# Schedule retuning of the fused pre-LN attention and FFN layer: placement of side work in the PE and ACT step loops, start steps of the post-attention groups, and issue steps of the K loads

A Trainium2 kernel in raw Bass, reviewed for correctness before it was run.

## The reference

~~~python
import numpy as np
import jax
import jax.numpy as jnp
def _softmax(x, axis=-1):
    return jax.nn.softmax(x, axis=axis)
def _gelu(x):
    return jax.nn.gelu(x, approximate=True)
def _silu(x):
    return jax.nn.silu(x)
def _sigmoid(x):
    return jax.nn.sigmoid(x)
def _layernorm(x, axis=-1, eps=1e-05):
    m = jnp.mean(x, axis=axis, keepdims=True)
    v = jnp.var(x, axis=axis, keepdims=True)
    return (x - m) / jnp.sqrt(v + eps)
def _scatter_add(tgt, idx, src, axis=0):
    return tgt.at[idx].add(src)
def _segment_sum(src, seg, n):
    return jax.ops.segment_sum(src, seg, n)
kernel_name = 'mk_seq_preln_d1_jaxref_r8_7f64cf'
def setup_inputs(seed: int=0):
    np.random.seed(seed)
    _w = jnp.asarray
    def _L0_attn_setup():
        import jax, jax.numpy as jnp
        import numpy as np
        B, S, D, H = (2, 256, 256, 16)
        HD = D // H
        def _alibi_slopes(num_heads):
            ratio = 2.0 ** (-8.0 / num_heads)
            return ratio ** jnp.arange(1, num_heads + 1, dtype=jnp.float32)
        key = jax.random.key(seed)
        ks = jax.random.split(key, 9)
        sd = 1.0 / np.sqrt(D)
        inp = {'x': jax.random.normal(ks[0], (B, S, D), dtype=jnp.float32)}
        for i, name in enumerate(['Wq', 'Wk', 'Wv', 'Wo']):
            inp[name] = jax.random.normal(ks[1 + i], (D, D), dtype=jnp.float32) * sd
        for i, name in enumerate(['bq', 'bk', 'bv', 'bo']):
            inp[name] = jax.random.normal(ks[5 + i], (D,), dtype=jnp.float32) * 0.02
        return inp
    _L0_attn_in = _L0_attn_setup()
    def _L0_ffn_setup():
        import jax, jax.numpy as jnp
        import numpy as np
        EPS = 1e-08
        def _quantize(w):
            gamma = jnp.mean(jnp.abs(w))
            return jnp.clip(jnp.round(w / (gamma + EPS)), -1.0, 1.0)
        def _bitlinear(x, w):
            return jnp.matmul(x, _quantize(w).T)
        key = jax.random.key(seed)
        k1, k2, k3, k4 = jax.random.split(key, 4)
        d, h = (256, 704)
        x = jax.random.normal(k1, (4, 256, d), dtype=jnp.float32)
        w1 = jax.random.normal(k2, (h, d), dtype=jnp.float32)
        w2 = jax.random.normal(k3, (h, d), dtype=jnp.float32)
        w3 = jax.random.normal(k4, (d, h), dtype=jnp.float32)
        return {'x': x, 'w1': w1, 'w2': w2, 'w3': w3}
    _L0_ffn_in = _L0_ffn_setup()
    _d = {'L0_attn_x': _L0_attn_in['x'], 'L0_attn_Wq': _L0_attn_in['Wq'], 'L0_attn_bq': _L0_attn_in['bq'], 'L0_attn_Wk': _L0_attn_in['Wk'], 'L0_attn_bk': _L0_attn_in['bk'], 'L0_attn_Wv': _L0_attn_in['Wv'], 'L0_attn_bv': _L0_attn_in['bv'], 'L0_attn_Wo': _L0_attn_in['Wo'], 'L0_attn_bo': _L0_attn_in['bo'], 'L0_ffn_w1': _L0_ffn_in['w1'], 'L0_ffn_w2': _L0_ffn_in['w2'], 'L0_ffn_w3': _L0_ffn_in['w3']}
    _x0 = _d['L0_attn_x']
    _d['L0_attn_x'] = jax.random.normal(jax.random.fold_in(jax.random.key(seed), 1), (1, 2048, 256), dtype=_x0.dtype)
    del _x0
    return _d
def reference(L0_attn_x, L0_attn_Wq, L0_attn_bq, L0_attn_Wk, L0_attn_bk, L0_attn_Wv, L0_attn_bv, L0_attn_Wo, L0_attn_bo, L0_ffn_w1, L0_ffn_w2, L0_ffn_w3):
    def _L0_attn_ref(x, Wq, bq, Wk, bk, Wv, bv, Wo, bo):
        import jax, jax.numpy as jnp
        import numpy as np
        B, S, D, H = (2, 256, 256, 16)
        HD = D // H
        def _alibi_slopes(num_heads):
            ratio = 2.0 ** (-8.0 / num_heads)
            return ratio ** jnp.arange(1, num_heads + 1, dtype=jnp.float32)
        b, s, d = x.shape
        def proj(W, bias):
            return (x @ W + bias).reshape(b, s, H, HD).transpose(0, 2, 1, 3)
        q, k, v = (proj(Wq, bq), proj(Wk, bk), proj(Wv, bv))
        scores = jnp.einsum('bhqd,bhkd->bhqk', q, k) / jnp.sqrt(jnp.float32(HD))
        distances = jnp.arange(1 - s, 1, dtype=jnp.float32)
        bias = _alibi_slopes(H)[None, :, None, None] * distances[None, None, None, :]
        scores = scores + bias
        causal = jnp.tril(jnp.ones((s, s), dtype=bool))[None, None]
        scores = jnp.where(causal, scores, jnp.finfo(scores.dtype).min)
        attn = jax.nn.softmax(scores, axis=-1)
        ctx = jnp.einsum('bhqk,bhkd->bhqd', attn, v)
        ctx = ctx.transpose(0, 2, 1, 3).reshape(b, s, d)
        return ctx @ Wo + bo
    def _L0_ffn_ref(x, w1, w2, w3):
        import jax, jax.numpy as jnp
        import numpy as np
        EPS = 1e-08
        def _quantize(w):
            gamma = jnp.mean(jnp.abs(w))
            return jnp.clip(jnp.round(w / (gamma + EPS)), -1.0, 1.0)
        def _bitlinear(x, w):
            return jnp.matmul(x, _quantize(w).T)
        x1 = _bitlinear(x, w1)
        x2 = _bitlinear(x, w2)
        hidden = jax.nn.sigmoid(x1) * x2
        return _bitlinear(hidden, w3)
    x = L0_attn_x
    x = x + _L0_attn_ref(_layernorm(x, axis=-1), L0_attn_Wq, L0_attn_bq, L0_attn_Wk, L0_attn_bk, L0_attn_Wv, L0_attn_bv, L0_attn_Wo, L0_attn_bo)
    x = x + _L0_ffn_ref(_layernorm(x, axis=-1), L0_ffn_w1, L0_ffn_w2, L0_ffn_w3)
    return x
_drawn_inputs = setup_inputs
def setup_inputs(seed=0):
    import zlib
    import numpy as np
    out = dict(_drawn_inputs(seed))
    spreads = {}
    factors = {'L0_attn_bq': 6.572, 'L0_attn_bk': 8.0}
    for name, (base, spread) in spreads.items():
        noise = np.random.default_rng([zlib.crc32(name.encode()), seed]).standard_normal(out[name].shape)
        drawn = base * np.exp(spread * noise) if base else spread * noise
        out[name] = jnp.asarray(drawn.astype(out[name].dtype))
    for name, factor in factors.items():
        out[name] = (out[name] * factor).astype(out[name].dtype)
    return out
~~~

## The kernel before

This version passed the check below.

Parts that the change does not touch are left out, as marked.

~~~python
import concourse.bass as bass
from concourse import mybir
from contextlib import ExitStack
def preln_layer(nc, x, Wq, bq, Wk, bk, Wv, bv, Wo, bo, w1, w2, w3, alibi, out):
    F32, F32R, BF16 = mybir.dt.float32, mybir.dt.float32r, mybir.dt.bfloat16
    ALU = mybir.AluOpType
    ACT = mybir.ActivationFunctionType
    AX = mybir.AxisListType
    _, T, D = x.shape
    FH = w1.shape[0]
    H = 16
    HD = D // H
    P = 128
    CH = 512
    NCH = T // CH
    TPC = CH // P
    G = 4
    NHG = H // G
    KT = D // P
    FT = (FH + P - 1) // P
    FROWS = [min(P, FH - i * P) for i in range(FT)]
    HALF = CH // 2
    EPS = 1e-5
    QEPS = 1e-8
    NEG = -3.0e38
    VW = HD + 1
    R_ALIBI = 4 * HD
    R_MAX = 96
    R_END = R_MAX + 2
    KSLOTS, QSLOTS, PSLOTS = 8, 3, 7
    SBANKS, MBANKS = 3, 3
    K_DMAS, Q_DMAS, PART_DMAS = 2, 3, 2 * (P // (G * HD))
    units = [(c, hg) for c in range(NCH) for hg in range(NHG)]
    NU = len(units)
    n_steps = [TPC * (c + 1) for c, _ in units]
    first_step = [sum(n_steps[:u]) for u in range(NU + 1)]
    NS = first_step[NU]
    phase0 = [first_step[c * NHG] for c in range(NCH)] + [NS]
    steps = [(u, j) for u in range(NU) for j in range(n_steps[u])]
    piece0 = [sum(units[v][0] + 1 for v in range(u)) for u in range(NU + 1)]
    pieces = [(u, i) for u in range(NU) for i in range(units[u][0] + 1)]
    def n_turns(u):
        return G * TPC * (units[u][0] + 1)
    def turn_of(u, k):
        return k // (G * TPC), k // TPC % G, k % TPC
    def swap_step(u):
        v = u - 1
        return first_step[u] - (3 if n_steps[v] > TPC else 2)
    LOADS_AT, TURNS_AT = 7, 9
    def turns_start(u):
        s0 = swap_step(u - 1) if u >= 2 else 0
        c, hg = units[u]
        return max(s0, phase0[c - 1] + TURNS_AT) if hg == 0 and c >= 1 else s0
    def pre_groups(c):
        return ([("xT", c, k) for k in range(KT)] + [(w, c, m) for m in range(KT) for w in "kq"]
                + [("v", c, i) for i in range(TPC // 2)])
    weight_groups = [("w", i, k) for i in range(3) for k in range(2)]
    def post_groups(c):
        up = [[("up", c, h, m) for m in range(FT)] for h in range(2)]
        if c == NCH - 1:
            return ([("wo", c, 0), ("wo", c, 1), ("x2T", c, 0)] + up[0][:2] + [("x2T", c, 1)] + up[0][2:]
                    + up[1][:2] + [("down", c, 0)] + up[1][2:] + [("down", c, 1)])
        return ([("wo", c, 0), ("wo", c, 1), None, None, ("x2T", c, 0)] + up[0]
                + [("x2T", c, 1), ("down", c, 0)] + up[1] + [None, None, ("down", c, 1)])
    POST_AT = [None, 8, 8, 42]
    late = [("up", NCH - 2, 1, FT - 2), ("up", NCH - 2, 1, FT - 1), ("down", NCH - 2, 1)]
    side = [None] * NS
    for c in range(NCH):
        lst = pre_groups(c + 1) if c + 1 < NCH else []
        if c == 0:
            lst = lst[4:] + [None] * 3
        lst = lst + (weight_groups if c == 0 else [None] * (POST_AT[c] - len(lst)) + post_groups(c - 1))
        for i, g in enumerate(lst):
            if g and g not in late:
                side[phase0[c] + i] = g
    LN_AT = {0: 10, 1: 20, 2: -9, 3: -9}
    TERN_STEPS = range(0, 6)
    SIDE_COST = {"xT": (0.9, 0), "k": (1.7, 0), "q": (1.7, 0), "v": (1.7, 0.6), "w": (0.4, 0), "wo": (1.7, 1.4),
                 "x2T": (0.4, 0.6), "up": (0.9, 0.4), "down": (2.6, 0.6)}
    STEP_COST = 0.9, 1.8
    def turn_weight(u, k):
        i, h, t = turn_of(u, k)
        return 0.1 + 0.5 * (1 if i < units[u][0] else (t + 1) / TPC)
    def vector_room(s):
        c, ph = units[steps[s][0]][0], s - phase0[units[steps[s][0]][0]]
        cost = SIDE_COST.get(side[s] and side[s][0], (0, 0))
        u, j = steps[s]
        live = min(1, 1 - (j - TPC * c) / TPC)
        room = STEP_COST[0] + STEP_COST[1] * live + cost[0] - cost[1]
        if s in TERN_STEPS:
            room -= 1.5
        if c >= 1 and ph == POST_AT[c] + 3 or ph in (LN_AT[c], LN_AT[c] + 2):
            room -= 1.3
        if c >= 1 and ph in (4, 7):
            room -= 0.8
        return max(room, 0.3)
    step_turns = [[] for _ in range(NS)]
    step_swap = [None] * NS
    for u in range(1, NU):
        a, b = turns_start(u), swap_step(u)
        room = [vector_room(s) for s in range(a, b)]
        weight = [turn_weight(u, k) for k in range(n_turns(u))]
        s, done = a, 0.0
        for k in range(n_turns(u)):
            while (done + weight[k] / 2) / sum(weight) > sum(room[:s - a + 1]) / sum(room):
                s += 1
            step_turns[s].append((u, k))
            done += weight[k]
        step_swap[b] = u
    def turns_after(s, h):
        t = step_turns[s]
        return t[(len(t) * h + G - 1) // G:(len(t) * (h + 1) + G - 1) // G]
    bank_use = [("turn", 0, k) for k in range(n_turns(0))] + [("swap", 0)]
    for s in range(NS):
        bank_use += [("turn", *use) for use in step_turns[s]]
        bank_use += [("swap", step_swap[s])] if step_swap[s] else []
    use_no = {x: i for i, x in enumerate(bank_use)}
    turns_to = [0]
    for use in bank_use:
        turns_to.append(turns_to[-1] + (use[0] == "turn"))
    head_first, head_last = pre_groups(0) + pre_groups(1)[:2], [("gamma",)] + pre_groups(1)[2:4]
    head_groups = head_first + head_last
    post = post_groups(NCH - 1)
    tail_groups = [("ctxT",), late[0], ("ctxB",), late[1], *post[0:2], late[2], *post[2:]]
    order = head_groups + [g for g in side if g] + tail_groups
    number = {g: i for i, g in enumerate(order)}
    READS_LAST = {"gamma": "v", "ctxT": "v", "ctxB": "a", "xT": "a", "k": "a", "q": "a", "v": "v", "w": "a", "wo": "v",
                  "x2T": "v", "up": "v", "down": "v"}
    NHEAD, NTAIL0 = len(head_groups), len(order) - len(tail_groups)
# ... lines 130 to 144 left out
    parts = nc.dram_tensor("parts", (2, NCH, NHG, 2, HD, G, CH), F32, kind="Internal").ap()
    alibi_parts = nc.dram_tensor("alibi_parts", (2, H, T), F32, kind="Internal").ap()
    rden_dram = nc.dram_tensor("rden_dram", (NCH, H, CH), F32, kind="Internal").ap()
    ctx_dram = nc.dram_tensor("ctx_dram", (NCH, NHG, G, 32, CH), F32, kind="Internal").ap()
    es = ExitStack()
    with es:
        def sb(name, shape, dt=F32):
            return es.enter_context(nc.sbuf_tensor(name, shape, dt))
        def sem(name):
            return es.enter_context(nc.semaphore(name))
# ... lines 155 to 210 left out
        pS = es.enter_context(nc.psum_tensor("pS", [P, SBANKS, CH], F32))
        pO = es.enter_context(nc.psum_tensor("pO", [P, CH], F32))
        pM = es.enter_context(nc.psum_tensor("pM", [P, MBANKS, CH], F32))
        pW = es.enter_context(nc.psum_tensor("pW", [P, CH], F32))
# ... lines 215 to 275 left out
        def diag(u, j):
            return max(0, j - TPC * units[u][0]) * P
        def is_diag(u, j):
            return j >= TPC * units[u][0]
# ... lines 280 to 295 left out
        def _(sp):
# ... lines 297 to 323 left out
            def load_k(n):
                v, i = pieces[n]
                parts_there("k", i, units[v][1])
                if n >= KSLOTS:
                    pu, pi = pieces[n - KSLOTS]
                    sp.wait_ge(scores_ready, G * (first_step[pu] + TPC * pi + TPC))
                if n < KSLOTS:
                    sp.wait_ge(k_rows, n + 1)
# ... lines 332 to 338 left out
            def load_q(v):
                c, hg = units[v]
                parts_there("q", c, hg)
                if v >= QSLOTS:
                    sp.wait_ge(scores_ready, G * first_step[v - QSLOTS + 1])
                if v < QSLOTS:
                    sp.wait_ge(q_rows, v + 1)
# ... lines 346 to 370 left out
                n = den_rows(c)
                sp.dma_start(dens[0:n, :], by_head[0:n * H // P, HD, :].rearrange("h (i n) -> h i n", i=P // H))\
                    .then_inc(den_in, 16)
                for m in range(KT):
                    r, h0 = ctx_rows(c, m), m * P // HD
                    sp.dma_start(ctx_c[0:r, m, :], by_head[h0:h0 + r // HD, 0:HD, :])\
                        .then_inc(ctx_in, 16)
            def spread_rden(c):
                sp.wait_ge(rden_ok, c + 1)
                n = den_rows(c)
                sp.dma_start(rden_dram[c, 0:n * H // P, :].rearrange("h (i n) -> (h i) n", i=P // H), dens[0:n, :])\
                    .then_inc(rden_out, 16)
                sp.wait_ge(rden_out, 16 * (c + 1))
                if c >= 1:
                    need_side(sp, ("x2T", c - 1, 1))
                for m in range(KT):
                    r, h0 = ctx_rows(c, m), m * P // HD
                    rows = rden_dram[c, h0:h0 + r // HD, :].rearrange("h (a n) -> h a n", a=1)
                    sp.dma_start(den_c[0:r, m, :], rows.to_broadcast([r // HD, HD, CH])).then_inc(ctx_in, 16)
            def store_out(c, h):
                need_empty(sp, ("down", c, h))
                t0 = c * CH + h * HALF
                sp.dma_start(out[0, t0:t0 + HALF, :].rearrange("(t p) d -> p t d", p=P), fin)\
                    .then_inc(out_done, 16)
            load_x(0)
            sp.dma_start(al[:, 0, :], alibi).then_inc(al_in, 16)
            for dst, src in ((wk_s, Wk), (wq_s, Wq), (wv_s, Wv), (wo_s, Wo)):
                sp.dma_start(dst[:, :, :], src.rearrange("(k p) n -> p k n", p=P)).then_inc(w_in, 16)
            for dst, src in ((bq_raw, bq), (bias_k, bk)):
                sp.dma_start(dst[:, :], src.rearrange("(m p) -> p m", p=P), allow_slow_non_contiguous=True)\
                    .then_inc(w_in, 16)
            for dst, src in ((bv_b, bv), (bo_b, bo)):
                sp.dma_start(dst[:, :], src.rearrange("(a n) -> a n", a=1).to_broadcast([P, D]))\
                    .then_inc(w_in, 16)
            sp.wait_ge(pad_ok, 1)
            FF = (FT - 1) * P
            for i, w in enumerate((w1, w2)):
                sp.dma_start(w_rows[i][:, 0:FT - 1, :], w[0:FF, :].rearrange("(t p) n -> p t n", p=P))\
                    .then_inc(raw_in, 16)
                sp.dma_start(w_rows[i][0:FH - FF, FT - 1, :], w[FF:FH, :]).then_inc(raw_in, 16)
            sp.dma_start(w_rows[2], w3.rearrange("(t p) n -> p t n", p=P)).then_inc(raw_in, 16)
            sp.wait_ge(vself, 2)
            for part in range(2):
                sp.dma_start(alibi_parts[part, :, :].rearrange("h (i n) -> (h i) n", n=H * T // P),
                             al[:, 1 + part, :]).then_inc(al_out, 16)
            load_x(1)
            sp.wait_ge(al_out, 32)
            store_parts(("k", 0, 0))
            store_parts(("q", 0, 0))
            load_k(0)
            load_q(0)
            store_parts(("k", 0, 1))
            store_parts(("q", 0, 1))
            load_k(1)
            load_q(1)
            load_m(0)
            load_k(2)
            load_q(2)
            for g in head_last[1:]:
                store_parts(g)
            k_at, q_at = {}, {}
            for n in range(3, len(pieces)):
                v, i = pieces[n]
                c = units[v][0]
                s = max(0, first_step[v - 1] - 3)
                if n >= KSLOTS:
                    pu, pi = pieces[n - KSLOTS]
                    s = first_step[pu] + TPC * pi + TPC - 1
                if c >= 1:
                    s = max(s, phase0[c - 1] + LOADS_AT)
                k_at.setdefault(s, []).append(n)
            for v in range(3, NU):
                c = units[v][0]
                s = first_step[v - QSLOTS + 1] - 1
                if c >= 1:
                    s = max(s, phase0[c - 1] + LOADS_AT)
                q_at.setdefault(s, []).append(v)
            for s, (u, j) in enumerate(steps):
                c, hg = units[u]
                ph = s - phase0[c]
                g = side[s - 1] if s else None
                if g and g[0] in "kq":
                    store_parts(g)
                if g and g[0] == "down":
                    store_out(g[1], g[2])
                for n in k_at.get(s, []):
                    load_k(n)
                for v in q_at.get(s, []):
                    load_q(v)
                if step_swap[s]:
                    load_m(step_swap[s])
                if j == 0 and u >= 1:
                    store_ctx(u - 1)
                if ph == 1 and c >= 1:
                    load_ctx(c - 1)
                    load_x1(c - 1)
                    if c == NCH - 1:
                        load_x1(c)
                if ph == 3 and c + 2 < NCH:
                    load_x(c + 2)
                if ph == 4 and c >= 1:
                    spread_rden(c - 1)
                if u == NU - 1 and j == 1:
                    load_ctx(c)
                if u == NU - 1 and j == 6:
                    spread_rden(c)
            for g in tail_groups:
                if g[0] == "down":
                    store_out(g[1], g[2])
            sp.wait_ge(out_done, 16 * 2 * NCH)
        @block.gpsimd
        def _(pool):
            chain = [0]
            def link(ins):
                chain[0] += 1
                ins.then_inc(pself, 1)
                pool.wait_ge(pself, chain[0])
            link(nc.gpsimd.memset(mhalf[:, :], -0.5))
            link(nc.gpsimd.memset(minus1[:, :], -1.0))
            for i in range(2):
                ins = nc.gpsimd.memset(w_rows[i][FROWS[FT - 1]:P, FT - 1, :], 0.0)
            ins.then_inc(pad_ok, 1)
            pool.wait_ge(pad_ok, 1)
            link(nc.gpsimd.memset(ident[:, :], 0.0))
            link(nc.gpsimd.affine_select(out=ident[:, :], in_=ident[:, :], compare_op=ALU.not_equal, fill=1.0,
                                         base=0, pattern=[[-1, P]], channel_multiplier=1))
            link(nc.gpsimd.tensor_copy(identb[:, :], ident[:, :]))
            link(nc.gpsimd.memset(mask[:, :], 0.0))
            link(nc.gpsimd.affine_select(out=mask[:, CH - P:CH], in_=mask[:, CH - P:CH], compare_op=ALU.is_ge,
# ... lines 500 to 556 left out
            for s, (u, j) in enumerate(steps):
                c = units[u][0]
                ph = s - phase0[c]
                g = side[s]
                if g and g[0] in "kq":
                    split_lo(g)
# ... lines 563 to 568 left out
                if ph == 2 and c == NCH - 1:
                    add_bo(c)
                if (c >= 1 and ph == POST_AT[c] + 2) or ph == LN_AT[c] + 1:
                    powers += 1
                    power(powers)
# ... lines 574 to 576 left out
        def _(act):
# ... lines 578 to 595 left out
                elif kind == "w":
                    need_side(act, g)
                    wb = bank(g).bitcast(BF16)
                    if g[1] < 2:
                        outs = [((w1T, w2T)[g[1]][:, g[2], :], wb[:, 0:FH])]
                    else:
                        src = wb[:, 0:3 * D].rearrange("p (t n) -> p t n", t=3)
                        full = 3 - g[2]
                        outs = [(w3T[:, 3 * g[2]:3 * g[2] + full, :], src[:, 0:full, :])]
                        if full < 3:
                            r = FROWS[FT - 1]
                            outs.append((w3T[0:r, FT - 1, :], src[0:r, 2, :]))
                    for dst, src in outs:
                        ins = nc.scalar.activation(dst, src, ACT.Identity, bias=minus1[0:dst.shape[0], :])
                    ins.then_inc(side_a, 1)
                elif kind == "ctxB":
                    need_side(act, g)
                    act.wait_ge(ctx_ok, NCH)
                    nc.scalar.activation(ctx_c[P - G * HD:P, KT - 1, :], bank(g)[P - G * HD:P, :], ACT.Copy)\
                        .then_inc(side_a, 1)
                elif kind == "x2T":
                    need_side(act, g)
                    if g[1] < NCH - 1 and g[2] + g[1] >= 1 or g[1] == NCH - 1 and g[2] == 0:
                        need_side(act, ("up", g[1] - 1 + g[2], 1 - g[2], FT - 1))
                    nc.scalar.activation(x2T_of(g)[:, 0, :, :], bank(g).rearrange("p (k n) -> p k n", k=KT), ACT.Copy)\
                        .then_inc(half_a, 1)
                elif kind == "up":
                    i, rows = up_no[g], FROWS[g[3]]
                    need_side(act, g)
                    if i >= 2:
                        need_empty(act, ups[i - 2])
                    nc.scalar.activation(th[0:rows, i % 2, :], bank(g)[0:rows, 0:HALF], ACT.Tanh, scale=0.5)\
                        .then_inc(half_a, 1)
            def exps(s, h):
                u, j = steps[s]
                n = G * s + h
                q0 = diag(u, j)
                act.wait_ge(scores_ready, n + 1)
                if n >= PSLOTS:
                    act.wait_ge(pv_done, n - PSLOTS + 1)
                nc.scalar.activation(probs[:, n % PSLOTS, q0:CH], pS[:, n % SBANKS, q0:CH], ACT.Exp)\
                    .then_inc(probs_ready, 1)
            def save_ctx(u):
                act.wait_ge(pv_done, G * first_step[u + 1])
                if u >= 1:
                    act.wait_ge(ctx_out, 16 * u)
                nc.scalar.activation(ctx_raw[:, :], pO[:, :], ACT.Copy).then_inc(ctx_saved, 1)
            act.wait_ge(w_in, 128)
            nc.scalar.mul(bias_q[:, :], bq_raw[:, :], HD ** -0.5).then_inc(wsum_ok, 1)
            act.wait_ge(wsum_ok, 1)
            for g in head_first:
                if g[0] != "v":
                    side_op(g)
            act.wait_ge(raw_in, 80)
            for i in range(3):
                act.wait_ge(wsum_ok, i + 1)
                wr = w_rows[i].rearrange("p t n -> p (t n)")
                nc.scalar.activation(w_abs[:, 0:wr.shape[1]], wr, ACT.Abs, accum_out=wsum[:, i:i + 1])\
                    .then_inc(wsum_ok, 1)
            for g in head_last[1:]:
                side_op(g)
            for s, (u, j) in enumerate(steps):
                for h in range(G):
                    exps(s, h)
                    if h == 2 and side[s]:
                        side_op(side[s])
                if j == 0 and u >= 1:
                    save_ctx(u - 1)
            save_ctx(NU - 1)
            for g in tail_groups:
                side_op(g)
        @block.tensor
        def _(pe):
            def side_group(g):
                kind = g[0]
                if prev_user[number[g]] is not None:
                    need_empty(pe, order[prev_user[number[g]]])
                w = bank(g)
                if kind == "xT":
                    pe.wait_ge(xn_ok, g[1] + 1)
                    for t in range(TPC):
                        ins = pe.transpose(w[:, t * P:(t + 1) * P], xin[:, t, g[2] * P:(g[2] + 1) * P], ident[:, :])
                elif kind in "kq":
                    need_empty(pe, ("xT", g[1], KT - 1))
                    for k in range(KT):
                        ins = pe.matmul(w, (wk_s if kind == "k" else wq_s)[:, k, g[2] * P:(g[2] + 1) * P],
                                        xnT[:, k, :], start=k == 0, stop=k == KT - 1)
                elif kind == "v":
                    for i in range(2):
                        t = 2 * g[2] + i
                        for k in range(KT):
                            ins = pe.matmul(w[:, i * D:(i + 1) * D], xnT[:, k, t * P:(t + 1) * P], wv_s[:, k, :],
                                            start=k == 0, stop=k == KT - 1)
                elif kind == "gamma":
                    pe.wait_ge(wsum_ok, 4)
                    ins = pe.matmul(w[:, 0:3], ones, wsum[:, 0:3], start=True, stop=True)
                elif kind == "w":
                    wb = w.bitcast(BF16)
                    if g[1] == 0 or g[1] == 1:
                        pe.wait_ge(tern_ok, 3)
                        for t, r in enumerate(FROWS):
                            ins = pe.transpose(wb[:, t * P:t * P + r], tern_v[g[1]][0:r, t, g[2] * P:(g[2] + 1) * P],
                                               identb[0:r, 0:r])
                    else:
                        for i in range(3):
                            f = 3 * g[2] + i
                            r = FROWS[f]
                            for m in range(KT):
                                ins = pe.transpose(wb[0:r, i * D + m * P:i * D + (m + 1) * P],
                                                   tern_v[2][:, m, f * P:f * P + r], identb[:, :])
                elif kind == "ctxT":
                    pe.wait_ge(ctx_saved, NU)
                    for t in range(TPC):
                        ins = pe.transpose(w[:, t * P:(t + 1) * P], ctx_raw[:, t * P:(t + 1) * P], ident[:, :])
                elif kind == "ctxB":
                    need_empty(pe, ("ctxT",))
                    for t in range(TPC):
                        ins = pe.transpose(w[:, t * P:(t + 1) * P], ctx_n[:, t, :], ident[:, :])
                elif kind == "wo":
                    pe.wait_ge(ctx_ok, g[1] + 1)
                    if g[1] == NCH - 1:
                        need_empty(pe, ("ctxB",))
                    for i in range(2):
                        t = 2 * g[2] + i
                        for m in range(KT):
                            ins = pe.matmul(w[:, i * D:(i + 1) * D], ctx_c[:, m, t * P:(t + 1) * P], wo_s[:, m, :],
                                            start=m == 0, stop=m == KT - 1)
                elif kind == "x2T":
                    pe.wait_ge(xn2_ok, g[1] + 1 + (g[2] if g[1] == NCH - 1 else 0))
# ... lines 725 to 744 left out
                                                w3T[0:r, f, :], start=f == 0 and part == 0,
                                                stop=f == FT - 1 and part == 1)
                ins.then_inc(side_ready, 1)
            def max_turn(u, k):
                i, h, t = turn_of(u, k)
                c = units[u][0]
                if k == 0:
                    pe.wait_ge(q_in[u % QSLOTS], Q_DMAS * 16 * (u // QSLOTS + 1))
                n = piece0[u] + i
                if h == 0 and t == 0:
                    pe.wait_ge(k_in[n % KSLOTS], K_DMAS * 16 * (n // KSLOTS + 1))
                x = ("turn", u, k)
                need_max_bank(pe, x)
                N = CH if i < c else (t + 1) * P
                pe.matmul(max_bank(x)[:, 0:N], qst[0:R_MAX, u % QSLOTS, h, t * P:(t + 1) * P],
                          kst[0:R_MAX, n % KSLOTS, h, 0:N], start=True, stop=True).then_inc(max_ready, 1)
            def swap_max(u):
                x = ("swap", u)
                need_max_bank(pe, x)
                pe.wait_ge(nm_ok, u + 1)
                pe.transpose(max_bank(x)[0:G * TPC, 0:P], nm[:, :], ident[:, :]).then_inc(max_ready, 1)
            def scores(s, h):
                u, j = steps[s]
                n = G * s + h
                if n >= SBANKS:
                    pe.wait_ge(probs_ready, n - SBANKS + 1)
                if j == 0 and h == 0:
                    pe.wait_ge(m_in, 32 * (u + 1))
                q0 = diag(u, j)
                sl = (piece0[u] + j // TPC) % KSLOTS
                b = j % TPC * P
                ins = pe.matmul(pS[:, n % SBANKS, q0:CH], kst[0:R_END, sl, h, b:b + P],
                                qst[0:R_END, u % QSLOTS, h, q0:CH], start=True, stop=not is_diag(u, j))
                if is_diag(u, j):
                    ins = pe.matmul(pS[:, n % SBANKS, q0:q0 + P], identb[:, :], maskb[:, :], start=False, stop=True)
                ins.then_inc(scores_ready, 1)
            def weighted(s):
                u, j = steps[s]
                q0 = diag(u, j)
                if j == 0 and u >= 1:
                    pe.wait_ge(ctx_saved, u)
                for h in range(G):
                    pe.wait_ge(probs_ready, G * s + h + 1)
                    pe.matmul(pO[32 * h:32 * h + VW, q0:CH], vals[:, j, units[u][1] * G + h, :],
                              probs[:, (G * s + h) % PSLOTS, q0:CH], start=j == 0, stop=j == n_steps[u] - 1)\
                        .then_inc(pv_done, 1)
            pe.wait_ge(const_ok, 1)
            pe.wait_ge(w_in, 128)
            for g in head_first:
                side_group(g)
            for k in range(n_turns(0)):
                max_turn(0, k)
            swap_max(0)
            for g in head_last:
                side_group(g)
            pe.wait_ge(rows_ok, 1)
            for g in head_groups:
                if bank_of[number[g]] > 0:
                    need_empty(pe, g)
            for s, (u, j) in enumerate(steps):
                for h in range(G):
                    scores(s, h)
                    for use in turns_after(s, h):
                        max_turn(*use)
                    if h == 1 and side[s]:
                        side_group(side[s])
                    if h == 2 and s:
                        weighted(s - 1)
                if step_swap[s]:
                    swap_max(step_swap[s])
            weighted(NS - 1)
            pe.wait_ge(probs_ready, G * NS)
            for g in tail_groups:
                side_group(g)
        @block.vector
        def _(dve):
            chain = [0]
            def link(ins):
                chain[0] += 1
                ins.then_inc(vself, 1)
                dve.wait_ge(vself, chain[0])
            def variances(src, t0, t1):
                for t in range(t0, t1):
                    ins = nc.vector.bn_stats(st[:, t, :], src[:, t, :])
                link(ins)
                for t in range(t0, t1):
                    ins = nc.vector.bn_aggr(mv[:, t, :], st[:, t, :])
                link(ins)
            def var_eps(t0=0, t1=TPC):
                nc.vector.tensor_scalar(ve[:, t0:t1], mv[:, t0:t1, 1], EPS, None, ALU.add).then_inc(var_ok, 1)
            def normalise(dst, src, n, t0=0, t1=TPC):
                dve.wait_ge(rstd_ok, n)
                for t in range(t0, t1):
                    ins = nc.vector.tensor_scalar(dst[:, t, :], src[:, t, :], mv[:, t, 0:1], rstd[:, t:t + 1],
                                                  ALU.subtract, ALU.mult)
                return ins
            def side_op(g):
                kind = g[0]
                if kind == "v":
                    need_side(dve, g)
                    t0 = g[1] * TPC + 2 * g[2]
                    for t in range(2):
                        ins = nc.vector.tensor_tensor(vals[:, t0 + t, :, 0:HD],
                                                      bank(g)[:, t * D:(t + 1) * D].rearrange("p (h d) -> p h d", h=H),
                                                      bv_b[:, :].rearrange("p (h d) -> p h d", h=H), ALU.add)
                    ins.then_inc(side_v, 1)
                elif kind == "wo":
                    need_side(dve, g)
                    if g[2] == 0:
                        dve.wait_ge(xb_ok, TPC * (g[1] + 1))
                    t0 = 2 * g[2]
                    rows = x1_of(g[1])
                    nc.vector.tensor_tensor(rows[:, t0:t0 + 2, :], bank(g).rearrange("p (t n) -> p t n", t=2),
                                            rows[:, t0:t0 + 2, :], ALU.add).then_inc(side_v, 1)
                    need_empty(dve, g)
                    variances(rows, t0, t0 + 2)
                    if g[1] == NCH - 1:
                        var_eps(t0, t0 + 2)
                    elif g[2] == 1:
                        var_eps()
                elif kind == "ctxT":
                    need_side(dve, g)
                    src = bank(g).rearrange("p (x r) -> p x r", r=32)
                    link(nc.vector.reciprocal(rd[:, :], src[:, :, HD]))
                    for t in range(TPC):
                        by_head = rd[:, t * G:(t + 1) * G].rearrange("p (h o) -> p h o", o=1)
                        ins = nc.vector.tensor_tensor(ctx_n[:, t, P - G * HD:P].rearrange("p (h d) -> p h d", h=G),
                                                      src[:, t * G:(t + 1) * G, 0:HD],
                                                      by_head.to_broadcast([P, G, HD]), ALU.mult)
                    ins.then_inc(side_v, 1)
                elif kind == "x2T":
                    dve.wait_ge(half_a, half_no[g] + 1)
                    nc.vector.tensor_tensor(x2T_of(g)[:, 1, :, :], bank(g).rearrange("p (k n) -> p k n", k=KT),
# ... lines 878 to 904 left out
            def max_turn(u, k):
# ... lines 906 to 912 left out
                if i < units[u][0]:
                    nc.vector.tensor_reduce(dst, bank, AX.X, ALU.max).then_inc(max_free, 1)
                else:
                    sc = bank[:, 0:(t + 1) * P]
                    nc.vector.tensor_tensor_reduce(out=sc, in0=sc, in1=mask[:, CH - (t + 1) * P:CH], scale=1.0,
                                                   scalar=NEG, op0=ALU.add, op1=ALU.max, accum_out=dst)\
                        .then_inc(max_free, 1)
            def negate(u):
                dve.wait_ge(max_free, turns_to[use_no[("turn", u, n_turns(u) - 1)] + 1])
                if u >= 1:
                    dve.wait_ge(max_ready, use_no[("swap", u - 1)] + 1)
                nc.vector.tensor_reduce(nm[:, :], pm[:, u % 2, :, 0:units[u][0] + 1], AX.X, ALU.max, negate=True)\
                    .then_inc(nm_ok, 1)
            def split_max(u):
# ... lines 927 to 971 left out
            link(nc.vector.tensor_scalar(thr[:, 1, 0:3], bank(g)[:, 0:3], 1.0 / (FH * D), QEPS, ALU.mult, ALU.add))
            link(nc.vector.tensor_scalar(thr[:, 0, 0:3], thr[:, 1, 0:3], 0.5, None, ALU.mult))
            nc.vector.tensor_scalar(thr[:, 1, 0:3], thr[:, 0, 0:3], -1.0, None, ALU.mult).then_inc(side_v, 1)
            need_empty(dve, g)
            rstds = 2
            for s, (u, j) in enumerate(steps):
# ... lines 978 to 983 left out
                if s in TERN_STEPS:
                    n, i = s // 2, (2, 0, 1)[s // 2]
                    if s % 2 == 0:
                        if n == 1:
                            dve.wait_ge(tern_ok, 1)
                        nc.vector.tensor_scalar(tern_v[i], w_rows[i], thr[:, 0, i:i + 1], None, ALU.is_gt)\
                            .then_inc(gt_ok, 1)
                    else:
# ... lines 992 to 994 left out
                if s == TERN_STEPS[-1] + 1:
                    dve.wait_ge(tern_ok, 3)
                    nc.vector.memset(vals[:, T // P // 2:T // P, :, HD:VW], 1.0).then_inc(gt_ok, 1)
                if side[s]:
                    side_op(side[s])
                if ph == 4 and c >= 1:
                    invert(c - 1)
                if ph == 7 and c >= 1:
                    norm_ctx(c - 1)
                if c >= 1 and ph == POST_AT[c] + 3:
                    rstds += 1
                    normalise(xn2, x1, rstds).then_inc(xn2_ok, 1)
# ... lines 1007 to 1029 left out
_INS = ["L0_attn_x", "L0_attn_Wq", "L0_attn_bq", "L0_attn_Wk", "L0_attn_bk", "L0_attn_Wv", "L0_attn_bv",
        "L0_attn_Wo", "L0_attn_bo", "L0_ffn_w1", "L0_ffn_w2", "L0_ffn_w3"]
def _alibi_table(heads, tokens):
# ... lines 1033 to 1035 left out
    distances = np.arange(1 - tokens, 1, dtype=np.float32)
    return (slopes[:, None] * distances[None, :]).astype(np.float32).reshape(128, -1)
def kernel(**inputs):
    import numpy as _np
# ... lines 1040 to 1044 left out
    for name in _INS:
        a = _np.ascontiguousarray(inputs[name])
        arrays[f"in_{name}"] = a
        args.append(nc.dram_tensor(f"in_{name}", a.shape, _mybir.dt.from_np(a.dtype), kind="ExternalInput").ap())
    table = _alibi_table(16, inputs["L0_attn_x"].shape[1])
    arrays["alibi"] = table
    args.append(nc.dram_tensor("alibi", table.shape, _mybir.dt.float32, kind="ExternalInput").ap())
    shape = inputs["L0_attn_x"].shape
    args.append(nc.dram_tensor("out_0", shape, _mybir.dt.float32, kind="ExternalOutput").ap())
# ... lines 1054 to 1057 left out
~~~

## The change

The change re-times background work around the attention step loop. On PE each side group now follows the previous step's weighted sums, and on ACT each side op follows all four exponentials of its step, so the score, exp and PV chain is delayed less. The output projection and FFN of chunks 0 to 2 start at different points of the following phase (`POST_AT`). K pieces are fetched a step or two earlier (`LOADS_AT`, and `- 5` for pieces that use a slot for the first time), so they are resident before their max turns.

~~~diff
--- before.py
+++ after.py
@@ -45,9 +45,9 @@
         return k // (G * TPC), k // TPC % G, k % TPC
     def swap_step(u):
         v = u - 1
         return first_step[u] - (3 if n_steps[v] > TPC else 2)
-    LOADS_AT, TURNS_AT = 7, 9
+    LOADS_AT, TURNS_AT = 6, 8
     def turns_start(u):
         s0 = swap_step(u - 1) if u >= 2 else 0
         c, hg = units[u]
         return max(s0, phase0[c - 1] + TURNS_AT) if hg == 0 and c >= 1 else s0
@@ -61,9 +61,9 @@
             return ([("wo", c, 0), ("wo", c, 1), ("x2T", c, 0)] + up[0][:2] + [("x2T", c, 1)] + up[0][2:]
                     + up[1][:2] + [("down", c, 0)] + up[1][2:] + [("down", c, 1)])
         return ([("wo", c, 0), ("wo", c, 1), None, None, ("x2T", c, 0)] + up[0]
                 + [("x2T", c, 1), ("down", c, 0)] + up[1] + [None, None, ("down", c, 1)])
-    POST_AT = [None, 8, 8, 42]
+    POST_AT = [None, 9, 24, 40]
     late = [("up", NCH - 2, 1, FT - 2), ("up", NCH - 2, 1, FT - 1), ("down", NCH - 2, 1)]
     side = [None] * NS
     for c in range(NCH):
         lst = pre_groups(c + 1) if c + 1 < NCH else []
@@ -431,9 +431,9 @@
             k_at, q_at = {}, {}
             for n in range(3, len(pieces)):
                 v, i = pieces[n]
                 c = units[v][0]
-                s = max(0, first_step[v - 1] - 3)
+                s = max(0, first_step[v - 1] - 5)
                 if n >= KSLOTS:
                     pu, pi = pieces[n - KSLOTS]
                     s = first_step[pu] + TPC * pi + TPC - 1
                 if c >= 1:
@@ -656,9 +656,9 @@
                 side_op(g)
             for s, (u, j) in enumerate(steps):
                 for h in range(G):
                     exps(s, h)
-                    if h == 2 and side[s]:
+                    if h == 3 and side[s]:
                         side_op(side[s])
                 if j == 0 and u >= 1:
                     save_ctx(u - 1)
             save_ctx(NU - 1)
@@ -805,12 +805,12 @@
                 for h in range(G):
                     scores(s, h)
                     for use in turns_after(s, h):
                         max_turn(*use)
-                    if h == 1 and side[s]:
-                        side_group(side[s])
                     if h == 2 and s:
                         weighted(s - 1)
+                    if h == 2 and side[s]:
+                        side_group(side[s])
                 if step_swap[s]:
                     swap_max(step_swap[s])
             weighted(NS - 1)
             pe.wait_ge(probs_ready, G * NS)
~~~

## The check

The check is the build for the chip, then a run in the instruction-level simulator with its race detector on. The run must end, and the outputs must be finite and agree with the reference within bounds. The ways it can end:

A. it passes
B. a data race: two accesses to the same memory (SBUF, PSUM or DRAM) that nothing orders, a PSUM bank conflict among them
C. a semaphore race: a wait that different increments can meet, or an increment or clear that is not ordered with a wait and can change what the wait sees
D. deadlock or hang: instructions wait on each other for ever, whether the build finds the cycle, the simulator stops, or the run times out
E. NaN or inf turns up in an output or on the way
F. wrong values: finite, but they differ from the reference by more than the check allows
G. a read of memory that was never written or still holds another tile's data, or an access out of bounds
H. the build refuses the kernel: no space, an operand or instruction that the hardware rules do not allow, or a check of the builder such as low-precision accumulation
I. the chip stops the program with an error

## The review, before the run

Sizes: NCH=4, TPC=4, G=4, 16 units, `phase0` = 0, 16, 48, 96, NS=160.

**Side placement fits.** `post_groups(c)` has 22 entries.
- Phase 1: 9..30 of 32 steps.
- Phase 2: 24..45 of 48.
- Phase 3: 40..61 of 64, with offsets 17, 18 and 21 taken out as `late`, so the last side group sits at 56.
- No group overwrites another. `order` keeps its sequence, so `number`, `bank_of`, `prev_user` and the side counters are unchanged.

**PE and ACT reordering (deadlock).**
- PE step s is now scores 0..2, `weighted(s - 1)`, `side_group`, scores 3. ACT is exps 0..3, `side_op`, `save_ctx`.
- `exps(s,3)` needs `pv_done` for index 4s-4, the first PV of step s-1. That is in `weighted(s - 1)`, still ahead of `scores(s,3)`.
- `scores(s,3)` needs only `exps(s,0)`.
- `side_group(s)` may wait for `side_op` of step s-1 on ACT or DVE, and of PE's work those need only steps up to s-1.
- At a unit's first step, `weighted` waits for `ctx_saved`. ACT gives it after the `side_op` of that same step, whose PE group was issued one step earlier.
- `need_empty(act, ups[i - 2])` looks back to older DVE work. No cycle appears.

**PSUM.** The bank handoffs are still gated by `need_empty` and `need_side`. The `probs_ready` and `pv_done` distances do not change.

**Max turns against K slots.** `POST_AT` alters `vector_room`, so turns move between steps. A turn placed before its slot is freed would hang.
- The tightest case is unit 13, piece 3 (n=31). It reuses the slot of (11,2), freed at step 95, while unit 13's turns span 93..108.
- Piece 3 begins at 28.8/35.4 = 81 % of the weight. The room through step 95 is about 18 %, so it is safe.
- Units 14 and 15 have the same shape. Earlier units are freed before their turns start.
- `TURNS_AT` has no effect: `swap_step(u-1)` gives 10, 37 and 81 against 8, 24 and 56.

**K loads.**
- n=3 moves from step 5 to 3; n=4,5 from 9 to 7; n=6,7 from 13 to 11; n=8 from 7 to 6; n=12 from 23 to 22.
- The last `store_parts` of chunk 2 or 3 (`q`, m=1) is issued at phase step 6, above the loads in the same loop body. `LOADS_AT` = 6 is therefore the earliest legal value.
- Reused slots still wait on `scores_ready`; first uses still wait on `k_rows`.
- If `k_rows` is late, SP blocks earlier than before. PE can still run steps 3..5 with `load_m(1)` from SP step 2, steps 7..9 with `load_m(2)` from step 6, and steps 11..13 with `load_m(3)` from step 10.

**Parts semaphore.** At SP step 7 the order is now 4, 5, 9, so k(1,0) is awaited while k(1,1) may be in flight. One shared K counter would make that a semaphore race if k(1,0)'s stores could still be in flight when k(1,1)'s are issued. The old code already awaited q(1,0) at step 7 with q(1,1) in flight and passed, so either the counters are separate for the two m, or q(1,1)'s stores are issued only after q(1,0)'s have landed. `parts_there` is not shown.

**Buffers shared by the post groups.**
- `den_c` for chunk 2 waits for `x2T(1,1)`, now at phase 2 step 35; the wait comes at phase 3 step 4.
- `spread_rden(3)` at phase 3 step 54 waits for `x2T(2,1)`, now at 51.
- `load_x1(1)` at SP step 49 follows `store_out(0,1)` at 47. `load_x1(2)` at 97 follows `store_out(1,1)` at 94. Both stores hold `need_empty(sp, ("down", c, h))`.
- `ctx_c` is reloaded at phase step 1, or step 49 for chunk 3, well after the last `wo`.

**Layer-norm scratch (`mv`, `ve`, `rstd`).** Phase 1 uses it at 9..12 for post work and at 20..22 for chunk 3. Phases 2 and 3 have no LN. `powers` and `rstds` keep the same order.

**Numerics and shapes.** No instruction's operand shapes change, and the arithmetic order per result is the same.

Least trusted: the earlier first-use `load_k` calls, because the producer of `k_rows` and the body of `parts_there` are not shown.

A 86, B 3, C 3, D 5, E 0.5, F 1, G 0.5, H 0.5, I 0.5 (percent)

Forecast: A

## The result

The version passed the check.

## An earlier try

An earlier version of this change deadlocked:

~~~text
DeadlockException: Deadlock detected!
simulate(): machine quiescent with 53 timeline(s) still parked — deadlock:
  core 0 I-10431: parked on DeviceAcquire { device: Engine { engine: DVE, component: ISSUE_QUEUE }, role: OTHER, parts: DeviceParts { mask: 65535, mode: 0 } }
  core 0 I-1162: parked on SemWait { wait: SyncWait { sync_type: semaphore, id: 144, ant_name: Some("scores_ready"), wait_mode: sem_ge_imm, wait_value: Some(67), wait_reg: None }, receive_overhead_ns: 4 }
  core 0 I-221: parked on SemWait { wait: SyncWait { sync_type: semaphore, id: 147, ant_name: Some("ctx_saved"), wait_mode: sem_ge_imm, wait_value: Some(4), wait_reg: None }, receive_overhead_ns: 0 }
  core 0 I-3826: parked on DeviceAcquire { device: Engine { engine: PE, component: WAIT_STAGE }, role: OTHER, parts: DeviceParts { mask: 65535, mode: 0 } }
  core 0 I-3826: parked on SemWait { wait: SyncWait { sync_type: semaphore, id: 116, ant_name: Some("xn_ok"), wait_mode: sem_ge_imm, wait_value: Some(3), wait_reg: None }, receive_overhead_ns: 29 }
  core 0 I-3827: parked on DeviceAcquire { device: Engine { engine: PE, component: WAIT_STAGE }, role: OTHER, parts: DeviceParts { mask: 65535, mode: 0 } }
[cut]
~~~

From that version to this one:

~~~diff
--- before.py
+++ after.py
@@ -40,46 +40,46 @@
     piece0 = [sum(units[v][0] + 1 for v in range(u)) for u in range(NU + 1)]
     pieces = [(u, i) for u in range(NU) for i in range(units[u][0] + 1)]
     def n_turns(u):
         return G * TPC * (units[u][0] + 1)
     def turn_of(u, k):
         return k // (G * TPC), k // TPC % G, k % TPC
     def swap_step(u):
         v = u - 1
         return first_step[u] - (3 if n_steps[v] > TPC else 2)
-    LOADS_AT, TURNS_AT = 7, 9
+    LOADS_AT, TURNS_AT = 6, 8
     def turns_start(u):
         s0 = swap_step(u - 1) if u >= 2 else 0
         c, hg = units[u]
         return max(s0, phase0[c - 1] + TURNS_AT) if hg == 0 and c >= 1 else s0
     def pre_groups(c):
         return ([("xT", c, k) for k in range(KT)] + [(w, c, m) for m in range(KT) for w in "kq"]
                 + [("v", c, i) for i in range(TPC // 2)])
     weight_groups = [("w", i, k) for i in range(3) for k in range(2)]
     def post_groups(c):
         up = [[("up", c, h, m) for m in range(FT)] for h in range(2)]
         if c == NCH - 1:
             return ([("wo", c, 0), ("wo", c, 1), ("x2T", c, 0)] + up[0][:2] + [("x2T", c, 1)] + up[0][2:]
                     + up[1][:2] + [("down", c, 0)] + up[1][2:] + [("down", c, 1)])
         return ([("wo", c, 0), ("wo", c, 1), None, None, ("x2T", c, 0)] + up[0]
                 + [("x2T", c, 1), ("down", c, 0)] + up[1] + [None, None, ("down", c, 1)])
-    POST_AT = [None, 8, 8, 42]
+    POST_AT = [None, 9, 24, 40]
     late = [("up", NCH - 2, 1, FT - 2), ("up", NCH - 2, 1, FT - 1), ("down", NCH - 2, 1)]
     side = [None] * NS
     for c in range(NCH):
         lst = pre_groups(c + 1) if c + 1 < NCH else []
         if c == 0:
             lst = lst[4:] + [None] * 3
         lst = lst + (weight_groups if c == 0 else [None] * (POST_AT[c] - len(lst)) + post_groups(c - 1))
         for i, g in enumerate(lst):
             if g and g not in late:
                 side[phase0[c] + i] = g
-    LN_AT = {0: 14, 1: 29, 2: -9, 3: -9}
+    LN_AT = {0: 10, 1: 20, 2: -9, 3: -9}
     TERN_STEPS = range(0, 6)
     SIDE_COST = {"xT": (0.9, 0), "k": (1.7, 0), "q": (1.7, 0), "v": (1.7, 0.6), "w": (0.4, 0), "wo": (1.7, 1.4),
                  "x2T": (0.4, 0.6), "up": (0.9, 0.4), "down": (2.6, 0.6)}
     STEP_COST = 0.9, 1.8
     def turn_weight(u, k):
         i, h, t = turn_of(u, k)
         return 0.1 + 0.5 * (1 if i < units[u][0] else (t + 1) / TPC)
     def vector_room(s):
         c, ph = units[steps[s][0]][0], s - phase0[units[steps[s][0]][0]]
@@ -651,19 +651,19 @@
                 act.wait_ge(wsum_ok, i + 1)
                 wr = w_rows[i].rearrange("p t n -> p (t n)")
                 nc.scalar.activation(w_abs[:, 0:wr.shape[1]], wr, ACT.Abs, accum_out=wsum[:, i:i + 1])\
                     .then_inc(wsum_ok, 1)
             for g in head_last[1:]:
                 side_op(g)
             for s, (u, j) in enumerate(steps):
                 for h in range(G):
                     exps(s, h)
-                    if h == 2 and side[s]:
+                    if h == 3 and side[s]:
                         side_op(side[s])
                 if j == 0 and u >= 1:
                     save_ctx(u - 1)
             save_ctx(NU - 1)
             for g in tail_groups:
                 side_op(g)
         @block.tensor
         def _(pe):
             def side_group(g):
@@ -800,22 +800,22 @@
             pe.wait_ge(rows_ok, 1)
             for g in head_groups:
                 if bank_of[number[g]] > 0:
                     need_empty(pe, g)
             for s, (u, j) in enumerate(steps):
                 for h in range(G):
                     scores(s, h)
                     for use in turns_after(s, h):
                         max_turn(*use)
-                    if h == 1 and side[s]:
-                        side_group(side[s])
                     if h == 2 and s:
                         weighted(s - 1)
+                    if h == 2 and side[s]:
+                        side_group(side[s])
                 if step_swap[s]:
                     swap_max(step_swap[s])
             weighted(NS - 1)
             pe.wait_ge(probs_ready, G * NS)
             for g in tail_groups:
                 side_group(g)
         @block.vector
         def _(dve):
             chain = [0]
~~~

## Which parts matter

Each of these was run through the same check:

- the change without its part at lines 49 to 49 (from `LOADS_AT, TURNS_AT = 7, 9`) of the kernel before: passed the check
- the change without its part at lines 65 to 65 (from `POST_AT = [None, 8, 8, 42]`) of the kernel before: passed the check
- the change without its part at lines 435 to 435 (from `s = max(0, first_step[v - 1] - 3)`) of the kernel before: passed the check

## Why

**The moved side work on PE and ACT.** Apart from max turns, PE step s now runs scores 0 to 2, `weighted(s - 1)`, `side_group(side[s])`, then scores 3. ACT runs four exps, `side_op`, then `save_ctx`.

- `scores(s,3)` has n = 4s+3 and waits for `probs_ready` 4s+1, which `exps(s,0)` gives. It does not wait for the side op.
- `exps(s,3)` waits for `pv_done` 4s-3 (PSLOTS = 7). That is the first PV of step s-1, and PE issues it before the side group of step s.
- At a unit's first step s, `save_ctx(u - 1)` runs after `side_op(side[s])`. PE issued that side group in step s. PE waits for the save only in `weighted(s)`, one step later.

The last point has a narrow margin. Suppose PE ran `side_group(side[s - 1])` just after `weighted(s - 1)`. At a unit's first step, `weighted` would wait for `ctx_saved`. ACT's `save_ctx` would sit behind a side op whose PE group comes after `weighted`, and the two would hang. Step 16, with `("xT", 2, 0)`, is such a step (not run).

**Layer-norm steps.** Going by its diff, the earlier try had the old code plus `LN_AT = {0: 14, 1: 29, ...}`, and the `- 5` that also stands in this version.

In code order, PE at step 16, h = 1, reaches `side_group(("xT", 2, 0))`, whose `pe.wait_ge(xn_ok, g[1] + 1)` needs 3. `scores(16,2)` comes after it. ACT's `exps(16,2)` needs `scores_ready` 4·16+2+1 = 67, as in the dump. The dump's `ctx_saved` wait for 4 fits SP's `store_ctx(3)` at step 16, and ACT would signal that only after the four exps of step 16.

So these PE, ACT and SP waits all lead back to the third `xn_ok`. `vector_room` charges `ph in (LN_AT[c], LN_AT[c] + 2)`, which suggests DVE normalises at `LN_AT[c] + 2`. Phase 0 has 16 steps, so `ph` goes up to 15. With 14 the normalise step would be 16, which phase 0 never reaches. With 10 it is step 12, four steps before PE asks. Chunk 3 is normalised at phase-1 step 22 and wanted at step 48. The DVE test itself is left out, so that link is an inference.

The new placement alone would not have cured this: the side group still belongs to step 16.

**Post groups.** The 22 entries from `POST_AT` 9, 24 and 40 end at 30, 45 and 61, in phases of 32, 48 and 64 steps. In phase 1 the post work uses `mv` and `rstd` at steps 9 to 12 and the layer norm uses them at 20 to 22. Had `LN_AT[1]` been 11, the layer norm at 11 would have overwritten the statistics of `wo` at 9 and 10 before the normalise at 12, if DVE's left-out lines are as inferred above (not run). The version with the old `POST_AT` also passed.

**K loads.** First-use pieces keep `sp.wait_ge(k_rows, n + 1)` and reused slots keep their `scores_ready` wait, so an earlier issue step changes when SP blocks and the order of its loads (n = 4 and 5 now come ahead of 9), but not these waits. In the printed schedule `LOADS_AT` moves n = 8 and n = 12 alone. `TURNS_AT` moves nothing, because `swap_step(u - 1)` gives 10, 37 and 81 against 8, 24 and 56. Undoing that line passed, and undoing `- 5` passed.

**Not settled.** The PE and ACT moves were not tried one without the other. All three part-left-out runs contain both. `parts_there`, the producer of `k_rows` and the place of DVE's max turns within its step are left out.

## On a chip

A simulator pass does not show that the new order is faster on a chip, nor how real DMA latency shifts SP against PE; no run above was on a chip. The Trainium skill's PSUM page says a collision in one bank and quadrant is an error rather than a stall. By the printed code, `scores_ready`/`probs_ready` guard `pS` and `pv_done`/`ctx_saved` guard `pO`.

## The review in hindsight

The forecast of a pass was right. It was decided under "PE and ACT reordering": "`exps(s,3)` needs `pv_done` for index 4s-4, the first PV of step s-1", placed ahead of `scores(s,3)`, and the note that ACT gives `ctx_saved` after a side op "whose PE group was issued one step earlier". Those two lines, with the ones on `scores(s,3)` and `side_group(s)`, cover the new order between PE and ACT. On PE the side group now also follows the max turns of `turns_after(s, 2)`; the review did not set that against DVE's order, which is partly left out.

One step was wrong without harm: "`LOADS_AT` = 6 is therefore the earliest legal value." It assumed that the bounded loads read the parts stored in that same phase. Listing `pieces` shows that the bound moves only n = 8 = (6,0) and n = 12 = (8,0). Both are chunk-0 K pieces, stored long before, so phase step 6 is not their limit.

The review gave the layer-norm steps as 20 to 22 and 9 to 12 but checked them only for shared scratch. It did not set phase 0's normalise step against the phase length or against the first `xT` that needs it, which is where the earlier try most likely broke; this change leaves `LN_AT` alone, so its own result did not turn on that.

## What to carry to other kernels

When work is tied to a step number inside a phase, check that its last offset, such as `LN_AT[c] + 2`, lies inside the phase and before the consumer's step. When side work moves inside an in-order engine's loop, write each engine's order for one step, and again for a step that carries an extra wait such as a buffer hand-over. Before calling a constant a limit, list which items it really moves: here one of the retuned numbers moved nothing.
